# A change to a kernel

A Trainium2 kernel in raw Bass. Each change is traced through the code before it is run; then its result is given, and at the end why.

## The inputs

From the reference program:

~~~python
kernel_name = 'mk_gnn_resnorm_d2_gnn_r8_790b30'
~~~

The reference program's inputs, by name, type and shape:

~~~text
x: float32 [1250, 1024]
src: int32 [20000]
dst: int32 [20000]
L0_gnn_W_self0: float32 [1024, 1024]
L0_gnn_W_neigh0: float32 [1024, 1024]
L0_gnn_b0: float32 [1024]
L0_gnn_W_self1: float32 [1024, 1024]
L0_gnn_W_neigh1: float32 [1024, 1024]
L0_gnn_b1: float32 [1024]
L1_gnn_W: float32 [1024, 1024]
L1_gnn_b: float32 [1024]
~~~

## The kernel

This version passes the check below. Parts that the changes do not touch are left out, as marked.

~~~python
from contextlib import ExitStack
import concourse.bass as bass
from concourse import mybir
P = 128
PSUM_COLS = 512
WINDOW = 48
NO_NODE = 4095
SKIP = 1 << 22
KEY_SHIFT = 2048
EPS = 1e-5
F32 = mybir.dt.float32
F32R = mybir.dt.float32r
I32 = mybir.dt.int32
ACT = mybir.ActivationFunctionType
ALU = mybir.AluOpType
AX_X = mybir.AxisListType.X
def build(nc, x, src, dst, w_self0, w_neigh0, b0, w_self1, w_neigh1, b1, w_gcn, b_gcn, out):
    N, D = x.shape
    E = src.shape[0]
    NT = -(-N // P)
    LAST = N - (NT - 1) * P
    KD = D // P
    NC = D // PSUM_COLS
    EP = 125
    EC = E // EP
    BATCH = EC // NT
    SLOTS = 2
    PAIRS = NT // SLOTS
    BLOCK = NT * P
    CELLS = NT * P * BLOCK
    HALO = EC + 2 * WINDOW
    PAIR_KEYS = BLOCK // EC
    ZEROS = 2 * P
    KEY_LOAD = 1000
    assert E == EP * EC and EC % NT == 0 and NT % SLOTS == 0 and KD % SLOTS == 0
    assert E % KEY_LOAD == 0 and KEY_LOAD % PAIR_KEYS == 0 and KEY_LOAD <= D
    assert BATCH * WINDOW <= BLOCK and N < KEY_SHIFT - 1 and SKIP > CELLS
# ... lines 38 to 43 stand in the diff
            return ctx.enter_context(nc.sbuf_tensor(name, shape, dt))
        def sem(name):
            return ctx.enter_context(nc.semaphore(name))
        def dram(name, shape, dt=F32):
            return nc.dram_tensor(name, shape, dt, kind="Internal").ap()
# ... lines 49 to 54 stand in the diff
        u_hi = sb("u_hi", [P, NT, D], F32R)
        u_lo = sb("u_lo", [P, NT, D], F32R)
        w_hi = sb("w_hi", [P, KD, D], F32R)
        w_lo = sb("w_lo", [P, KD, D], F32R)
        xt_hi = sb("xt_hi", [P, SLOTS, D], F32R)
        xt_lo = sb("xt_lo", [P, SLOTS, D], F32R)
        adj = sb("adj", [P, SLOTS, BLOCK], F32R)
        ones = sb("ones", [P, 2], F32R)
        xin = sb("xin", [P, SLOTS, D], F32)
        raw = sb("raw", [P, SLOTS, D], F32)
        outb = sb("outb", [P, SLOTS, D], F32)
        bias = sb("bias", [P, D], F32)
        zeros = sb("zeros", [P, ZEROS], F32)
        ident = sb("ident", [P, P], F32)
        key = sb("key", [P, HALO], F32)
# ... lines 70 to 75 stand in the diff
        mult_slot = sb("mult_slot", [P, SLOTS, BATCH], F32)
        bad = sb("bad", [P, 4], F32)
        flag = sb("flag", [P, 2], I32)
        dinv = sb("dinv", [P, NT], F32)
        degc = sb("degc", [P, SLOTS], F32)
        dsum = sb("dsum", [P, NT], F32)
        dpart = sb("dpart", [P, SLOTS, NT], F32)
        dsqrt = sb("dsqrt", [P, NT], F32)
        dscale = sb("dscale", [P, NT], F32)
# ... lines 85 to 100 stand in the diff
        edges_in = sem("edges_in")
        halo_set = sem("halo_set")
        ident_zero = sem("ident_zero")
        ident_ready = sem("ident_ready")
        ones_ready = sem("ones_ready")
# ... lines 106 to 111 stand in the diff
        flag_ready = sem("flag_ready")
        keys_out = sem("keys_out")
        keys_in = sem("keys_in")
        keys_used = sem("keys_used")
        pair_eq = sem("pair_eq")
        pair_sum = sem("pair_sum")
        same = sem("same")
        batch_ready = sem("batch_ready")
        batch_copied = sem("batch_copied")
# ... lines 121 to 127 stand in the diff
        xt_turned = sem("xt_turned")
        xt_hi_done = sem("xt_hi_done")
        xt_lo_done = sem("xt_lo_done")
        w_hi_done = sem("w_hi_done")
        w_lo_done = sem("w_lo_done")
        w_used = sem("w_used")
        acc_full = sem("acc_full")
        acc_free = sem("acc_free")
        u_hi_done = sem("u_hi_done")
        u_lo_done = sem("u_lo_done")
        res_done = sem("res_done")
        deg_step = sem("deg_step")
        dsum_zero = sem("dsum_zero")
# ... lines 141 to 159 stand in the diff
        def rows(t):
            return LAST if isinstance(t, int) and t == NT - 1 else P
        def tiles(eng, body):
            with eng.Fori(0, PAIRS - 1) as i:
                for s in range(SLOTS):
# ... lines 165 to 170 stand in the diff
            return buf[:, :, bass.ds(c * P, P)]
        block = ctx.enter_context(nc.Block())
# ... lines 173 to 195 stand in the diff
                    sp.wait_ge(dsum_part, NT)
# ... lines 197 to 261 stand in the diff
                            sp.wait_ge(scattered[s], 16 * EC // SLOTS)
# ... lines 263 to 269 stand in the diff
            for s in range(SLOTS):
                sp.wait_ge(stored[s], 16 * ((STORE[GCN_AGG] + 1) * PAIRS + 1))
        @block.gpsimd
        def _(pool):
            nc.gpsimd.memset(e_dst[0:EP, :], NO_NODE).then_inc(halo_set, 1)
            nc.gpsimd.memset(e_src[0:EP, :], NO_NODE).then_inc(halo_set, 1)
# ... lines 276 to 280 left out
            pool.wait_ge(zeros_ready, 1)
            def clear(table, done):
# ... lines 283 to 289 stand in the diff
                    if scattered_before or not isinstance(i, int):
# ... lines 291 to 297 stand in the diff
                    for j in range(BATCH):
                        pool.indirect_dma_start(
                            table, bass.IndirectOffsetOnAxis(ap=idx_slot[0:EP, s, j:j + 1], axis=0),
                            mult_slot[0:EP, s, j:j + 1], None, bounds_check=CELLS - 1, oob_is_err=False,
                        ).then_inc(scattered[s], 16)
                for s in range(SLOTS):
                    batch(0, s)
# ... lines 305 to 310 stand in the diff
                pool.dma_start(keys_scr.rearrange("(p c) -> p c", c=EC), key[0:EP, WINDOW:WINDOW + EC]).then_inc(keys_out, 16)
                pool.wait_ge(keys_out, 16)
                spread = keys_scr.rearrange("(n k) -> n k", k=KEY_LOAD)
                with pool.Fori(0, E // KEY_LOAD) as n:
# ... lines 315 to 328 stand in the diff
                    act.wait_ge(wt_turned, c + 1)
# ... lines 330 to 344 stand in the diff
                elif q == SELF1:
                    act.wait_ge(res_done, t + 1)
                elif q == MEAN0:
                    act.wait_ge(relu_done, t + 1)
                else:
                    act.wait_ge(norm_done, (0 if q == MEAN1 else NT) + t + 1)
                n = rows(t) if q == GCN_AGG else P
                act.dma_start(results[q][bass.ds(t * P, n), :], outb[0:n, s, :]).then_inc(stored[s], 16)
            def evict(q, t, s):
                if q in (NEIGH0, NEIGH1):
                    act.wait_ge(acc_full, q * NT + t + 1)
                    nc.scalar.activation(row(u_hi, t), acc[:, s, :], ACT.Copy).then_inc(u_hi_done, 1)
                elif q == GCN_LIN:
                    act.wait_ge(acc_free, SLOTS + q * NT + t + 1)
                    nc.scalar.activation(row(u_hi, t), outb[:, s, :], ACT.Copy, scale=dscale[:, bass.ds(t, 1)]
                                         ).then_inc(u_hi_done, 1)
                else:
                    if q in (MEAN1, GCN_AGG):
                        act.wait_ge(mv_done, (0 if q == MEAN1 else NT) + t + 1)
                        nc.scalar.activation(std[:, s:s + 1], mv[:, s, 1:2], ACT.Sqrt, bias=eps[:, 0:1]).then_inc(std_done, 1)
                    store(q, t, s)
# ... lines 366 to 388 stand in the diff
                dve.wait_ge(xt_hi_done, l * NT + t + 1)
                nc.vector.tensor_tensor(xt_lo[:, s, :], turned[:, :], xt_hi[:, s, :].bitcast(F32), ALU.subtract
                                        ).then_inc(xt_lo_done, 1)
            def split_lo(l, c, s):
                dve.wait_ge(w_hi_done, l * KD + c + 1)
                if l == LIN[GCN_LIN]:
# ... lines 395 to 401 stand in the diff
                def then_next(ins):
                    steps[0] += 1
                    ins.then_inc(prep, 1)
# ... lines 405 to 418 stand in the diff
                for index, r_hi, r_lo, s_hi, s_lo in ((idx_in, dst_hi, dst_lo, src_hi, src_lo),
                                                      (idx_out, src_hi, src_lo, dst_hi, dst_lo)):
                    at = index[0:EP, :]
                    then_next(nc.vector.scalar_tensor_tensor(at, s_hi, float(P), r_lo, ALU.mult, ALU.add))
                    then_next(nc.vector.scalar_tensor_tensor(at, s_lo, float(BLOCK), at, ALU.mult, ALU.add))
                    then_next(nc.vector.scalar_tensor_tensor(at, r_hi, float(P * BLOCK), at, ALU.mult, ALU.add))
                dve.wait_ge(bad_summed, 1)
# ... lines 426 to 431 stand in the diff
                            c = n * (KEY_LOAD // PAIR_KEYS) + m
                            eq = adj[0:EP, 1, :].rearrange("p (e k) -> p e k", k=PAIR_KEYS)
                            mine = key[0:EP, own].unsqueeze(2).broadcast_to([EP, EC, PAIR_KEYS])
                            all_of = bias[0:EP, bass.ds(m * PAIR_KEYS, PAIR_KEYS)].unsqueeze(1).broadcast_to([EP, EC, PAIR_KEYS])
# ... lines 436 to 448 stand in the diff
                own = key[0:EP, bass.ds(b * BATCH + WINDOW, BATCH)].unsqueeze(2).broadcast_to([EP, BATCH, WINDOW])
                for k, (first, found) in enumerate(((0, before), (WINDOW + 1, behind))):
                    near = windows(key[0:EP, bass.ds(b * BATCH + first, BATCH)])
                    nc.vector.tensor_tensor(eq, own, near, ALU.is_equal).then_inc(same, 1)
                    dve.wait_ge(same, b * STEPS + 2 * k + 1)
                    nc.vector.tensor_reduce(found, eq.bitcast(F32), AX_X, ALU.add).then_inc(same, 1)
                    dve.wait_ge(same, b * STEPS + 2 * k + 2)
                nc.vector.scalar_tensor_tensor(times, before, 1.0, behind, ALU.add, ALU.add).then_inc(same, 1)
                nc.vector.tensor_scalar(skip, before, 0.0, float(SKIP), ALU.is_gt, ALU.mult).then_inc(same, 1)
                dve.wait_ge(same, b * STEPS + 6)
# ... lines 459 to 464 stand in the diff
                return bass.AP(tensor=ap.tensor, offset=ap.offset, ap=[*ap.ap, [1, WINDOW]])
            def degrees(t, s):
                nc.vector.tensor_scalar(degc[:, s:s + 1], count[:, s, 0:1], 1.0, None, ALU.max).then_inc(deg_step, 1)
                dve.wait_ge(deg_step, 2 * t + 1)
                nc.vector.reciprocal(dinv[:, bass.ds(t, 1)], degc[:, s:s + 1]).then_inc(deg_step, 1)
# ... lines 470 to 472 left out
                nc.vector.tensor_tensor(dsum[:, :], dsum[:, :], dpart[:, s, :], ALU.add).then_inc(dsum_done, 1)
                dve.wait_ge(dsum_done, t + 1)
                dve.wait_ge(deg_step, 2 * t + 2)
            def norm(q, t, s):
                n = (0 if q == MEAN1 else NT) + t + 1
                for c in range(NC):
                    nc.vector.bn_stats(stats[:, s, c, :], outb[:, s, c * PSUM_COLS:(c + 1) * PSUM_COLS]).then_inc(stats_done, 1)
# ... lines 480 to 490 stand in the diff
                    dve.wait_ge(u_hi_done, (0 if q == NEIGH0 else NT) + t + 1)
                    nc.vector.tensor_tensor(row(u_lo, t), acc[:, s, :], row(u_hi, t).bitcast(F32), ALU.subtract).then_inc(acc_free, 1)
                    return
                dve.wait_ge(acc_full, q * NT + t + 1)
                if q in STORE:
                    dve.wait_ge(stored[s], 16 * (STORE[q] * PAIRS + pair + 1))
                elif q == GCN_LIN:
                    dve.wait_ge(stored[s], 16 * ((STORE[MEAN1] + 1) * PAIRS + 1))
                if q in biases:
                    dve.wait_ge(bias_full, 16 * (list(biases).index(q) + 1))
# ... lines 501 to 555 stand in the diff
                    if q in AGG and q + 1 in LIN and chunk is not None:
# ... lines 557 to 574 stand in the diff
                ins.then_inc(wt_turned, 1)
# ... lines 576 to 589 stand in the diff
                    for a, right in ((left[0], w_hi), (left[0], w_lo), (left[1], w_hi)):
                        for n in range(NC):
                            cols = slice(n * PSUM_COLS, (n + 1) * PSUM_COLS)
                            ins = nc.tensor.matmul(acc[:, s, cols], a, right[:, k, cols], start=(k == 0 and right is w_hi and a is left[0]),
                                                   stop=(k == KD - 1 and a is left[1]))
                    if k == KD - 1:
                        ins.then_inc(acc_full, 1)
                    elif s == SLOTS - 1:
                        ins.then_inc(w_used, 1)
            def aggregate(q, t, pair, s, chunk, exact):
                def typed(ap):
# ... lines 601 to 611 stand in the diff
                        nc.tensor.matmul(count[:, s, 0:2], a, typed(ones[0:n_k, :]), start=(k == 0), stop=(k == NT - 1))
                    for part in (u_hi, u_lo):
                        for n in range(NC):
                            cols = slice(n * PSUM_COLS, (n + 1) * PSUM_COLS)
                            ins = nc.tensor.matmul(acc[:, s, cols], a, typed(part[0:n_k, k, cols]),
                                                   start=(k == 0 and part is u_hi), stop=(k == NT - 1 and part is u_lo))
                ins.then_inc(acc_full, 1)
# ... lines 619 to 621 left out
            pe.wait_ge(ones_ready, 2)
            turn_tile(NEIGH0, 0, 0, 0)
            pe.wait_ge(bad_ready, 1)
            nc.tensor.matmul(count[0:1, 0, 0:1], bad[0:EP, 0:1], ones_f[0:EP, :], start=True, stop=True).then_inc(bad_summed, 1)
            for q in range(8):
                if q in LIN:
                    tiles(pe, lambda t, pair, s, chunk, q=q: linear(q, t, pair, s))
                    continue
# ... lines 630 to 637 stand in the diff
                    tiles(pe, lambda t, pair, s, chunk, q=q: aggregate(q, t, pair, s, chunk, False))
# ... lines 639 to 656 left out
~~~

## The check

Each version is built for the chip and then run in the instruction-level simulator with its race detector on. The run must end, and the outputs must be finite and agree with the reference within bounds. A version can fail by a data race, a semaphore race, a deadlock, NaN or inf, wrong values, a read of memory that it has not written, or a refusal by the build. The simulator fills memory that was never written with NaN and refuses most reads of bytes that still belong to an earlier tile. The race detector takes semaphore waits and drains, with what follows from them, as order. Queue order serves between TensorE's matmuls and transposes, except in the row-tile case below; on another engine it does not order a compute instruction's write after an earlier compute instruction's read, whatever the distance. It also counts as data races, when nothing orders them, two engines on one PSUM bank and 32-partition quadrant, reads included; two matmuls from different row tiles of one tiling mode into one bank and quadrant; and two Pool instructions in which different Q7 cores both read or both write the same 16 partitions, the cores being counted from each operand's start partition. A wait on an engine's compute instruction covers its earlier compute instructions. Most reads of SBUF or PSUM bytes last written under another tensor's name are refused, padding included.

## Change 1, to the kernel above

~~~diff
--- before.py
+++ after.py
@@ -38,6 +38,8 @@
     NEIGH0, SELF0, MEAN0, NEIGH1, SELF1, MEAN1, GCN_LIN, GCN_AGG = range(8)
     LIN = {NEIGH0: 0, SELF0: 1, NEIGH1: 2, SELF1: 3, GCN_LIN: 4}
     AGG = {MEAN0: 0, MEAN1: 1, GCN_AGG: 2}
+    TURN = {NEIGH0: 0, NEIGH1: 1, GCN_LIN: 2}
+    XIN = {NEIGH0: 0, MEAN0: 1, NEIGH1: 2, SELF1: 3, MEAN1: 4, GCN_LIN: 5, GCN_AGG: 6}
     STORE = {SELF0: 0, MEAN0: 1, SELF1: 2, MEAN1: 3, GCN_AGG: 4}
     with ExitStack() as ctx:
         def sb(name, shape, dt):
@@ -49,6 +51,8 @@
         self_scr = dram("self_scr", [NT * P, D])
         h_scr = dram("h_scr", [NT * P, D])
         y_scr = dram("y_scr", [NT * P, D])
+        xt_hi_scr = dram("xt_hi_scr", [NT * P, D])
+        xt_lo_scr = dram("xt_lo_scr", [NT * P, D])
         keys_scr = dram("keys_scr", [E])
         adj_in = dram("adj_in", [CELLS, 1])
         adj_out = dram("adj_out", [CELLS, 1])
@@ -70,6 +74,8 @@
         idx_in = sb("idx_in", [P, EC], I32)
         idx_out = sb("idx_out", [P, EC], I32)
         mult = sb("mult", [P, EC], F32)
+        loops = sb("loops", [P, EC], F32)
+        ones_nt = sb("ones_nt", [P, NT], F32)
         pairs = sb("pairs", [P, EC], F32)
         repeat = sb("repeat", [P, 4, BATCH], F32)
         idx_slot = sb("idx_slot", [P, SLOTS, BATCH], I32)
@@ -85,16 +91,18 @@
         stats = sb("stats", [P, SLOTS, NC, 6], F32)
         mv = sb("mv", [P, SLOTS, 2], F32)
         std = sb("std", [P, SLOTS], F32)
+        var = sb("var", [P, SLOTS], F32)
         rstd = sb("rstd", [P, SLOTS], F32)
         eps = sb("eps", [P, 1], F32)
         scrap_dve = sb("scrap_dve", [P, 1], F32)
         scrap_pool = sb("scrap_pool", [P, 1], F32)
         ones_f = sb("ones_f", [P, 1], F32)
-        e_dst = outb[:, 0, 0:HALO].bitcast(I32)
-        e_src = outb[:, 0, HALO:2 * HALO].bitcast(I32)
-        part = [outb[:, 1, i * EC:(i + 1) * EC].bitcast(I32) for i in range(4)]
-        sums = [outb[:, 0, 2 * HALO + i * EC:2 * HALO + (i + 1) * EC] for i in range(2)]
-        assert 2 * HALO + 2 * EC <= D and 4 * EC <= D
+        e_dst = bias[:, 0:HALO].bitcast(I32)
+        e_src = bias[:, HALO:2 * HALO].bitcast(I32)
+        e_part = [*(bias[:, 2 * HALO + i * EC:2 * HALO + (i + 1) * EC].bitcast(I32) for i in range(3)), mult[:, :].bitcast(I32)]
+        falls, long = (idx[:, :].bitcast(F32) for idx in (idx_in, idx_out))
+        assert 2 * HALO + 3 * EC <= D
+        raw_slots = [raw[:, 0, :], raw[:, 1, :], outb[:, 0, :], outb[:, 1, :]]
         acc = ctx.enter_context(nc.psum_tensor("acc", [P, SLOTS, D], F32))
         turned = ctx.enter_context(nc.psum_tensor("turned", [P, D], F32))
         count = ctx.enter_context(nc.psum_tensor("count", [P, SLOTS, PSUM_COLS], F32))
@@ -106,6 +114,7 @@
         zeros_ready = sem("zeros_ready")
         cleared_in = sem("cleared_in")
         cleared_out = sem("cleared_out")
+        diagonal_set = sem("diagonal_set")
         prep = sem("prep")
         bad_ready = sem("bad_ready")
         bad_summed = sem("bad_summed")
@@ -121,7 +130,9 @@
         scattered = [sem(f"scattered{s}") for s in range(SLOTS)]
         wt_turned = sem("wt_turned")
         xin_full = [sem(f"xin_full{s}") for s in range(SLOTS)]
-        raw_full = [sem(f"raw_full{s}") for s in range(SLOTS)]
+        raw_full = [sem(f"raw_full{s}") for s in range(2 * SLOTS)]
+        xt_stored = [sem(f"xt_stored{s}") for s in range(SLOTS)]
+        xt_full = [sem(f"xt_full{s}") for s in range(SLOTS)]
         adj_full = [sem(f"adj_full{s}") for s in range(SLOTS)]
         stored = [sem(f"stored{s}") for s in range(SLOTS)]
         bias_full = sem("bias_full")
@@ -141,19 +152,16 @@
         dsum_part = sem("dsum_part")
         dsum_done = sem("dsum_done")
         dsqrt_done = sem("dsqrt_done")
-        dscale_done = sem("dscale_done")
+        dscale_step = sem("dscale_step")
         relu_done = sem("relu_done")
-        loop_added = sem("loop_added")
-        z_done = sem("z_done")
         stats_done = sem("stats_done")
         mv_done = sem("mv_done")
         std_done = sem("std_done")
-        rstd_done = sem("rstd_done")
+        rstd_step = sem("rstd_step")
         norm_done = sem("norm_done")
         eps_ready = sem("eps_ready")
-        sources = {NEIGH0: x, SELF0: x, MEAN0: self_scr, NEIGH1: h_scr, SELF1: h_scr, MEAN1: self_scr,
-                   GCN_LIN: y_scr, GCN_AGG: y_scr}
-        made_by = {MEAN0: SELF0, NEIGH1: MEAN0, SELF1: MEAN0, MEAN1: SELF1, GCN_LIN: MEAN1, GCN_AGG: MEAN1}
+        sources = {NEIGH0: x, MEAN0: self_scr, NEIGH1: h_scr, SELF1: x, MEAN1: self_scr, GCN_LIN: y_scr, GCN_AGG: y_scr}
+        made_by = {MEAN0: SELF0, NEIGH1: MEAN0, MEAN1: SELF1, GCN_LIN: MEAN1, GCN_AGG: MEAN1}
         results = {SELF0: self_scr, MEAN0: h_scr, SELF1: self_scr, MEAN1: y_scr, GCN_AGG: out}
         weights = [w_neigh0, w_self0, w_neigh1, w_self1, w_gcn]
         biases = {SELF0: b0, SELF1: b1, GCN_LIN: b_gcn}
@@ -165,6 +173,15 @@
                     body(i * SLOTS + s, i, s, i * SLOTS + s)
             for s in range(SLOTS):
                 body(NT - SLOTS + s, PAIRS - 1, s, None)
+        def raw_slot(l, c):
+            return c % (2 * SLOTS) if l in (LIN[NEIGH0], LIN[SELF0], LIN[SELF1]) else c % SLOTS
+        def raw_count(l, c):
+            before = sum(raw_slot(m, d) == raw_slot(l, c) for m in range(l) for d in range(KD))
+            return before + sum(raw_slot(l, d) == raw_slot(l, c) for d in range(c + 1))
+        def raw_wait(l, c, s):
+            if isinstance(c, int):
+                return 16 * raw_count(l, c)
+            return 16 * raw_count(l, s) + 8 * (c - s)
         def row(buf, t):
             return buf[:, bass.ds(t, 1), :].rearrange("p a d -> p (a d)")
         def turned_part(buf, c):
@@ -173,23 +190,41 @@
         @block.sync
         def _(sp):
             def load_weights(l, c, s):
-                if l == LIN[GCN_LIN] and isinstance(c, int) and c < SLOTS:
-                    sp.wait_ge(res_done, NT - SLOTS + s + 1)
-                elif l > 0 or c >= SLOTS:
+                if not isinstance(c, int):
                     sp.wait_ge(w_lo_done, l * KD + c - SLOTS + 1)
-                sp.dma_start(raw[:, s, :], weights[l][bass.ds(c * P, P), :]).then_inc(raw_full[s], 16)
+                elif raw_slot(l, c) >= SLOTS and c < 2 * SLOTS:
+                    if l == LIN[SELF0]:
+                        sp.wait_ge(w_lo_done, LIN[SELF0] * KD)
+                    elif l == LIN[SELF1]:
+                        sp.wait_ge(stored[s % SLOTS], 16 * ((STORE[MEAN0] + 1) * PAIRS + 1))
+                elif raw_count(l, c) > 1:
+                    chunks = [m * KD + d for m in range(l + 1) for d in range(KD)
+                              if m * KD + d < l * KD + c and raw_slot(m, d) == raw_slot(l, c)]
+                    sp.wait_ge(w_lo_done, chunks[-1] + 1)
+                slot = s if not isinstance(c, int) else raw_slot(l, c)
+                sp.dma_start(raw_slots[slot], weights[l][bass.ds(c * P, P), :]).then_inc(raw_full[slot], 16)
             def load_tile(q, t, pair, s):
-                before, t_before = (q, t - SLOTS) if not isinstance(t, int) or t >= SLOTS else (q - 1, NT - SLOTS + s)
-                if before == GCN_AGG:
-                    sp.wait_ge(z_done, t_before + 1)
-                elif before in LIN:
-                    sp.wait_ge(xt_turned, LIN[before] * NT + t_before + 1)
+                before, t_before = q, t - SLOTS
+                if isinstance(t, int) and t < SLOTS:
+                    before = next((p for p in XIN if XIN[p] == XIN[q] - 1), None)
+                    t_before = NT - SLOTS + s
+                if before in TURN:
+                    sp.wait_ge(xt_turned, TURN[before] * NT + t_before + 1)
+                elif before == SELF1:
+                    sp.wait_ge(res_done, t_before + 1)
                 elif before in AGG:
                     sp.wait_ge(acc_free, SLOTS + before * NT + t_before + 1)
                 if q in made_by:
                     sp.wait_ge(stored[s], 16 * (STORE[made_by[q]] * PAIRS + pair + 2))
                 n = rows(t) if sources[q] is x else P
                 sp.dma_start(xin[0:n, s, :], sources[q][bass.ds(t * P, n), :]).then_inc(xin_full[s], 16)
+            def load_turned(q, t, s):
+                sp.wait_ge(acc_full, q * NT + t - SLOTS + 1)
+                if isinstance(t, int) and t < SLOTS:
+                    for b in range(SLOTS):
+                        sp.wait_ge(xt_stored[b], 16 + 32 * (TURN[q - 1] + 1) * PAIRS)
+                for scr, buf in ((xt_hi_scr, xt_hi), (xt_lo_scr, xt_lo)):
+                    sp.dma_start(buf[:, s, :].bitcast(F32), scr[bass.ds(t * P, P), :]).then_inc(xt_full[s], 16)
             def load_adj(q, t, s):
                 if isinstance(t, int) and t < SLOTS and q != MEAN0:
                     sp.wait_ge(acc_full, ({MEAN1: MEAN0, GCN_AGG: MEAN1}[q] + 1) * NT)
@@ -197,65 +232,48 @@
                 table = (adj_out if q == GCN_AGG else adj_in).rearrange("(a p b) o -> a p (b o)", p=P, b=BLOCK)
                 sp.dma_start(adj[:, s, :].bitcast(F32), table[bass.ds(t, 1), :, :].rearrange("a p b -> (a p) b")
                              ).then_inc(adj_full[s], 16)
-            def load_residual(t, s):
-                if isinstance(t, int) and t < SLOTS:
-                    sp.wait_ge(w_lo_done, (LIN[SELF1] + 1) * KD)
-                else:
-                    sp.wait_ge(res_done, t - SLOTS + 1)
-                n = rows(t)
-                sp.dma_start(raw[0:n, s, :], x[bass.ds(t * P, n), :]).then_inc(raw_full[s], 16)
             def load_bias(q):
                 if q == SELF0:
                     sp.wait_ge(flag_ready, 2)
                 else:
                     sp.wait_ge(acc_free, SLOTS + ({SELF1: SELF0, GCN_LIN: SELF1}[q] + 1) * NT)
                 sp.dma_start(bias[:, :], biases[q].rearrange("(a d) -> a d", a=1).broadcast_to([P, D])).then_inc(bias_full, 16)
-            def first_tiles(q):
-                for s in range(SLOTS):
-                    load_tile(q, s, 0, s)
-                    if q in AGG:
-                        load_adj(q, s, s)
-                        if q + 1 in LIN:
-                            load_weights(LIN[q + 1], s, s)
-                    if q == SELF1:
-                        load_residual(s, s)
+            def tile(q, t, pair, s):
+                if q in XIN:
+                    load_tile(q, t, pair, s)
+                if q in (SELF0, SELF1):
+                    load_turned(q, t, s)
+                if q in AGG:
+                    load_adj(q, t, s)
+                    if q + 1 in LIN and not (isinstance(t, int) and t >= KD):
+                        load_weights(LIN[q + 1], t, s)
             def other_tiles(q):
-                def body(t, pair, s):
-                    load_tile(q, t, pair, s)
-                    if q in AGG:
-                        load_adj(q, t, s)
-                        if q + 1 in LIN and not isinstance(t, int):
-                            load_weights(LIN[q + 1], t, s)
-                    if q == SELF1:
-                        load_residual(t, s)
                 with sp.Fori(1, PAIRS - 1) as i:
                     for s in range(SLOTS):
-                        body(i * SLOTS + s, i, s)
+                        tile(q, i * SLOTS + s, i, s)
                 for s in range(SLOTS):
-                    body(NT - SLOTS + s, PAIRS - 1, s)
+                    tile(q, NT - SLOTS + s, PAIRS - 1, s)
+            load_tile(NEIGH0, 0, 0, 0)
+            for c in range(2 * SLOTS):
+                load_weights(0, c, c)
             sp.wait_ge(halo_set, 2)
             for ids, where in ((dst, e_dst), (src, e_src)):
                 grid = ids.rearrange("(p c) -> p c", c=EC)
                 sp.dma_start(where[0:EP, WINDOW:WINDOW + EC], grid).then_inc(edges_in, 16)
                 sp.dma_start(where[1:EP, 0:WINDOW], grid[0:EP - 1, EC - WINDOW:EC]).then_inc(edges_in, 16)
                 sp.dma_start(where[0:EP - 1, WINDOW + EC:HALO], grid[1:EP, 0:WINDOW]).then_inc(edges_in, 16)
-            load_tile(NEIGH0, 0, 0, 0)
-            for c in range(KD):
-                load_weights(0, c, c % SLOTS)
-                if c == 1:
-                    load_tile(NEIGH0, 1, 0, 1)
+            for c in range(2 * SLOTS, KD):
+                load_weights(0, c, c)
+            load_tile(NEIGH0, 1, 0, 1)
             other_tiles(NEIGH0)
             for q in range(1, 8):
                 if q in LIN and q - 1 in LIN:
-                    for c in range(SLOTS):
+                    for c in range(2 * SLOTS):
                         load_weights(LIN[q], c, c)
-                    for s in range(SLOTS):
-                        load_tile(q, s, 0, s)
-                    for c in range(SLOTS, KD):
-                        load_weights(LIN[q], c, c % SLOTS)
-                    if q == SELF1:
-                        for s in range(SLOTS):
-                            load_residual(s, s)
+                    tile(q, 0, 0, 0)
+                    for c in range(2 * SLOTS, KD):
+                        load_weights(LIN[q], c, c)
+                    tile(q, 1, 0, 1)
                 else:
                     if q == MEAN0:
                         for s in range(SLOTS):
@@ -263,7 +281,8 @@
                     if q == GCN_AGG:
                         for s in range(SLOTS):
                             sp.wait_ge(scattered[s], 16 * EC)
-                    first_tiles(q)
+                    for s in range(SLOTS):
+                        tile(q, s, 0, s)
                 if q in biases:
                     load_bias(q)
                 other_tiles(q)
@@ -283,7 +302,7 @@
                 blocks = table.rearrange("(a p b) o -> a p (b o)", p=P, b=BLOCK)
                 for a in range(NT):
                     pool.dma_start(blocks[a].rearrange("p (c z) -> p c z", z=ZEROS), zeros[:, :].unsqueeze(1).broadcast_to([P, BLOCK // ZEROS, ZEROS])).then_inc(done, 16)
-            def scatter(table, cleared, index, scattered_before):
+            def scatter(table, cleared, index, counts, scattered_before):
                 def batch(i, s):
                     b = i * SLOTS + s
                     pool.wait_ge(batch_ready, b + 1)
@@ -291,7 +310,7 @@
                         pool.wait_ge(scattered[s], (i + scattered_before * PAIRS) * (16 * BATCH))
                     cols = bass.ds(b * BATCH, BATCH)
                     nc.gpsimd.tensor_copy(idx_slot[0:EP, s, :], index[0:EP, cols]).then_inc(batch_copied, 1)
-                    nc.gpsimd.tensor_copy(mult_slot[0:EP, s, :], mult[0:EP, cols]).then_inc(batch_copied, 1)
+                    nc.gpsimd.tensor_copy(mult_slot[0:EP, s, :], counts[0:EP, cols]).then_inc(batch_copied, 1)
                     pool.wait_ge(cleared, 16 * NT)
                     pool.wait_ge(batch_copied, (b + 1 + scattered_before * NT) * 2)
                     nc.gpsimd.tensor_tensor(scrap_pool[0:EP, :], mult_slot[0:EP, s, 0:1], mult_slot[0:EP, s, 0:1], ALU.add)
@@ -305,6 +324,9 @@
                 with pool.Fori(1, PAIRS) as i:
                     for s in range(SLOTS):
                         batch(i, s)
+            pool.wait_ge(ones_ready, 3)
+            pool.wait_ge(raw_full[raw_slot(0, KD - 1)], raw_wait(0, KD - 1, 0))
+            clear(adj_in, cleared_in)
             pool.wait_ge(flag_ready, 1)
             general = pool.value_load(flag[0:1, 0:1], min_val=0, max_val=1)
             with pool.If(general > 0):
@@ -315,14 +337,21 @@
                     pool.wait_ge(keys_used, n * (KEY_LOAD // PAIR_KEYS) + 1)
                     pool.dma_start(bias[0:EP, 0:KEY_LOAD], spread[bass.ds(n, 1), :].broadcast_to([EP, KEY_LOAD])
                                    ).then_inc(keys_in, 16)
-            clear(adj_in, cleared_in)
-            scatter(adj_in, cleared_in, idx_in, 0)
+            scatter(adj_in, cleared_in, idx_in, mult, 0)
             clear(adj_out, cleared_out)
-            scatter(adj_out, cleared_out, idx_out, 1)
+            pool.wait_ge(cleared_out, 16 * NT)
+            diagonal = bass.AP(tensor=adj_out.tensor, offset=0, ap=[[BLOCK + 1, P], [P * BLOCK + P, NT]])
+            pool.dma_start(diagonal, ones_nt[:, :], allow_slow_non_contiguous=True).then_inc(diagonal_set, 16)
+            pool.wait_ge(diagonal_set, 16)
+            scatter(adj_out, cleared_out, idx_out, loops, 1)
         @block.scalar
         def _(act):
             def turn_hi(l, t, s):
                 act.wait_ge(xt_turned, l * NT + t + 1)
+                if l < TURN[GCN_LIN]:
+                    act.wait_ge(xt_stored[s], 16 + 32 * l * PAIRS + 16 * (t - s))
+                else:
+                    act.wait_ge(xt_stored[s], 16 + 32 * TURN[GCN_LIN] * PAIRS)
                 nc.scalar.activation(xt_hi[:, s, :], turned[:, :], ACT.Copy).then_inc(xt_hi_done, 1)
             def split_hi(l, c, s):
                 if l == LIN[GCN_LIN]:
@@ -330,15 +359,19 @@
                     nc.scalar.activation(turned_part(w_hi, c), turned[:, :].rearrange("p (k o) -> p k o", k=KD), ACT.Copy
                                          ).then_inc(w_hi_done, 1)
                     return
-                act.wait_ge(raw_full[s], 16 * ((l * KD + c) // SLOTS + 1) if isinstance(c, int)
-                            else 8 * (l * KD + c - s) + 16)
+                slot = raw_slot(l, c) if isinstance(c, int) else s
+                act.wait_ge(raw_full[slot], raw_wait(l, c, s))
                 if l == LIN[NEIGH1]:
                     act.wait_ge(acc_full, (SELF0 + 1) * NT)
                 elif l > 0 and c < KD - 1:
                     act.wait_ge(w_used, (l * PAIRS - 1) * (KD - 1) + c + 1)
                 elif l > 0:
                     act.wait_ge(acc_full, {LIN[SELF0]: SELF0, LIN[SELF1]: SELF1}[l] * NT)
-                nc.scalar.activation(row(w_hi, c), raw[:, s, :], ACT.Copy).then_inc(w_hi_done, 1)
+                nc.scalar.activation(row(w_hi, c), raw_slots[slot], ACT.Copy).then_inc(w_hi_done, 1)
+            def store_turned(l, t, s):
+                act.wait_ge(xt_lo_done, l * NT + t + 1)
+                for scr, buf in ((xt_hi_scr, xt_hi), (xt_lo_scr, xt_lo)):
+                    act.dma_start(scr[bass.ds(t * P, P), :], buf[:, s, :].bitcast(F32)).then_inc(xt_stored[s], 16)
             def store(q, t, s):
                 if q == SELF0:
                     act.wait_ge(acc_free, SLOTS + q * NT + t + 1)
@@ -366,23 +399,29 @@
             act.wait_ge(eps_ready, 1)
             turn_hi(0, 0, 0)
             for c in range(KD):
-                split_hi(0, c, c % SLOTS)
+                split_hi(0, c, c)
+            store_turned(0, 0, 0)
             for q in range(8):
                 def body(t, pair, s, chunk, q=q):
-                    if q in LIN and not (isinstance(t, int) and t == NT - 1):
-                        turn_hi(LIN[q], t + 1, 1 - s)
-                    elif isinstance(t, int) and t == NT - 1 and q + 1 in LIN:
-                        turn_hi(LIN[q + 1], 0, 0)
-                        if q in LIN:
-                            for c in range(KD):
-                                split_hi(LIN[q + 1], c, c % SLOTS)
+                    last = isinstance(t, int) and t == NT - 1
+                    if q in TURN and not last:
+                        turn_hi(TURN[q], t + 1, 1 - s)
+                    elif last and q + 1 in TURN:
+                        turn_hi(TURN[q + 1], 0, 0)
+                    elif last and q + 1 in LIN:
+                        for c in range(KD):
+                            split_hi(LIN[q + 1], c, c)
                     evict(q, t, s)
+                    if q in (NEIGH0, NEIGH1) and not last:
+                        store_turned(TURN[q], t + 1, 1 - s)
+                    elif last and q + 1 == NEIGH1:
+                        store_turned(TURN[q + 1], 0, 0)
                     if q in AGG and q + 1 in LIN and chunk is not None:
                         split_hi(LIN[q + 1], chunk, s)
                 tiles(act, body)
                 if q == MEAN0:
-                    act.wait_ge(dsum_done, NT)
-                    nc.scalar.activation(dsqrt[:, :], dsum[:, :], ACT.Sqrt, bias=1.0).then_inc(dsqrt_done, 1)
+                    act.wait_ge(dscale_step, 1)
+                    nc.scalar.activation(dsqrt[:, :], dsum[:, :], ACT.Sqrt).then_inc(dsqrt_done, 1)
         @block.vector
         def _(dve):
             def turn_lo(l, t, s):
@@ -395,7 +434,8 @@
                     nc.vector.tensor_tensor(turned_part(w_lo, c), turned[:, :].rearrange("p (k o) -> p k o", k=KD),
                                             turned_part(w_hi, c).bitcast(F32), ALU.subtract).then_inc(w_lo_done, 1)
                 else:
-                    nc.vector.tensor_tensor(row(w_lo, c), raw[:, s, :], row(w_hi, c).bitcast(F32), ALU.subtract
+                    slot = raw_slot(l, c) if isinstance(c, int) else s
+                    nc.vector.tensor_tensor(row(w_lo, c), raw_slots[slot], row(w_hi, c).bitcast(F32), ALU.subtract
                                             ).then_inc(w_lo_done, 1)
             def edge_list():
                 steps = [0]
@@ -405,14 +445,15 @@
                     dve.wait_ge(prep, steps[0])
                 dve.wait_ge(edges_in, 16 * 6)
                 own = slice(WINDOW, WINDOW + EC)
-                dst_hi, dst_lo, src_hi, src_lo = (p[0:EP, :] for p in part)
+                dst_hi, dst_lo, src_hi, src_lo = (p[0:EP, :] for p in e_part)
                 nc.vector.scalar_tensor_tensor(key[0:EP, :], e_dst[0:EP, :], float(KEY_SHIFT), e_src[0:EP, :],
                                                ALU.mult, ALU.add)
-                falls, long = (v[0:EP, :] for v in sums)
-                nc.vector.tensor_tensor(falls, e_dst[0:EP, WINDOW + 1:WINDOW + 1 + EC], e_dst[0:EP, own], ALU.is_lt)
-                then_next(nc.vector.tensor_tensor(long, e_dst[0:EP, 2 * WINDOW:2 * WINDOW + EC], e_dst[0:EP, own], ALU.is_le))
-                then_next(nc.vector.tensor_tensor(falls, falls, long, ALU.add))
-                nc.vector.tensor_reduce(bad[0:EP, 0:1], falls, AX_X, ALU.add).then_inc(bad_ready, 1)
+                nc.vector.tensor_tensor(falls[0:EP, :], e_dst[0:EP, WINDOW + 1:WINDOW + 1 + EC], e_dst[0:EP, own], ALU.is_lt)
+                then_next(nc.vector.tensor_tensor(long[0:EP, :], e_dst[0:EP, 2 * WINDOW:2 * WINDOW + EC], e_dst[0:EP, own], ALU.is_le))
+                then_next(nc.vector.tensor_tensor(falls[0:EP, :], falls[0:EP, :], long[0:EP, :], ALU.add))
+                nc.vector.tensor_tensor(loops[0:EP, :], e_dst[0:EP, own], e_src[0:EP, own], ALU.is_equal)
+                then_next(nc.vector.tensor_reduce(bad[0:EP, 0:1], falls[0:EP, :], AX_X, ALU.add))
+                nc.vector.memset(bad[0:EP, 2:3], 0.0).then_inc(bad_ready, 1)
                 for ids, hi, lo in ((e_dst, dst_hi, dst_lo), (e_src, src_hi, src_lo)):
                     nc.vector.tensor_scalar(hi, ids[0:EP, own], 7, None, ALU.logical_shift_right)
                     then_next(nc.vector.tensor_scalar(lo, ids[0:EP, own], P - 1, None, ALU.bitwise_and))
@@ -426,6 +467,7 @@
                 nc.vector.tensor_scalar(flag[0:1, 0:1], count[0:1, 0, 0:1], 0.0, None, ALU.is_gt).then_inc(flag_ready, 1)
                 dve.wait_ge(flag_ready, 1)
                 general = dve.value_load(flag[0:1, 0:1], min_val=0, max_val=1)
+                found = outb[0:EP, 0, 0:EC]
                 with dve.If(general > 0):
                     with dve.Fori(0, E // KEY_LOAD) as n:
                         with dve.Fori(0, KEY_LOAD // PAIR_KEYS) as m:
@@ -436,13 +478,13 @@
                             dve.wait_ge(keys_in, (n + 1) * 16)
                             nc.vector.tensor_tensor(eq, mine, all_of, ALU.is_equal).then_inc(keys_used, 1)
                             dve.wait_ge(keys_used, c + 2)
-                            nc.vector.tensor_reduce(sums[0][0:EP, :], eq.bitcast(F32), AX_X, ALU.add).then_inc(pair_eq, 1)
+                            nc.vector.tensor_reduce(found, eq.bitcast(F32), AX_X, ALU.add).then_inc(pair_eq, 1)
                             dve.wait_ge(pair_eq, c + 1)
-                            nc.vector.tensor_tensor(pairs[0:EP, :], pairs[0:EP, :], sums[0][0:EP, :], ALU.add).then_inc(pair_sum, 1)
+                            nc.vector.tensor_tensor(pairs[0:EP, :], pairs[0:EP, :], found, ALU.add).then_inc(pair_sum, 1)
                             dve.wait_ge(pair_sum, c + 1)
                 nc.vector.memset(bad[0:EP, 1:2], 0.0).then_inc(flag_ready, 1)
             def repeats(b):
-                STEPS = 8
+                STEPS = 9
                 cols = bass.ds(b * BATCH, BATCH)
                 before, behind, times, skip = (repeat[0:EP, k, :] for k in range(4))
                 eq = adj[0:EP, 1, 0:BATCH * WINDOW].rearrange("p (c w) -> p c w", w=WINDOW)
@@ -459,6 +501,8 @@
                 nc.vector.tensor_tensor(mult[0:EP, cols], times, pairs[0:EP, cols], ALU.max).then_inc(same, 1)
                 nc.vector.tensor_tensor(idx_out[0:EP, cols], idx_out[0:EP, cols], skip, ALU.add).then_inc(same, 1)
                 dve.wait_ge(same, b * STEPS + 8)
+                nc.vector.tensor_tensor(loops[0:EP, cols], loops[0:EP, cols], mult[0:EP, cols], ALU.add).then_inc(same, 1)
+                dve.wait_ge(same, b * STEPS + 9)
                 nc.vector.tensor_tensor(idx_in[0:EP, cols], idx_in[0:EP, cols], skip, ALU.add).then_inc(batch_ready, 1)
                 dve.wait_ge(batch_ready, b + 1)
             def windows(ap):
@@ -480,11 +524,23 @@
                 dve.wait_ge(stats_done, n * NC)
                 nc.vector.memset(scrap_dve[:, :], 0.0)
                 nc.vector.bn_aggr(mv[:, s, :], stats[:, s, :, :]).then_inc(mv_done, 1)
+                dve.wait_ge(mv_done, n)
+                nc.vector.tensor_scalar(var[:, s:s + 1], mv[:, s, 1:2], EPS, None, ALU.add).then_inc(rstd_step, 1)
                 dve.wait_ge(std_done, n)
-                nc.vector.reciprocal(rstd[:, s:s + 1], std[:, s:s + 1]).then_inc(rstd_done, 1)
-                dve.wait_ge(rstd_done, n)
+                nc.vector.reciprocal(rstd[:, s:s + 1], std[:, s:s + 1]).then_inc(rstd_step, 1)
+                newton(rstd[:, s:s + 1], var[:, s:s + 1], std[:, s:s + 1], rstd_step, n * 6 - 4)
                 nc.vector.tensor_scalar(outb[:, s, :], outb[:, s, :], mv[:, s, 0:1], rstd[:, s:s + 1], ALU.subtract, ALU.mult
                                         ).then_inc(norm_done, 1)
+            def newton(root, value, spare, step, done):
+                dve.wait_ge(step, done)
+                nc.vector.tensor_tensor(spare, root, root, ALU.mult).then_inc(step, 1)
+                dve.wait_ge(step, done + 1)
+                nc.vector.tensor_tensor(spare, spare, value, ALU.mult).then_inc(step, 1)
+                dve.wait_ge(step, done + 2)
+                nc.vector.tensor_scalar(spare, spare, -0.5, 1.5, ALU.mult, ALU.add).then_inc(step, 1)
+                dve.wait_ge(step, done + 3)
+                nc.vector.tensor_tensor(root, root, spare, ALU.mult).then_inc(step, 1)
+                dve.wait_ge(step, done + 4)
             def evict(q, t, pair, s):
                 z = outb[:, s, :]
                 if q in (NEIGH0, NEIGH1):
@@ -501,55 +557,50 @@
                     nc.vector.tensor_tensor(z, acc[:, s, :], bias[:, :], ALU.add).then_inc(acc_free, 1)
                 if q == SELF1:
                     dve.wait_ge(acc_free, SLOTS + q * NT + t + 1)
-                    dve.wait_ge(raw_full[s], 16 * ((LIN[SELF1] + 1) * KD // SLOTS + pair + 1))
-                    nc.vector.tensor_tensor(z, z, raw[:, s, :], ALU.add).then_inc(res_done, 1)
+                    dve.wait_ge(xin_full[s], 16 * (XIN[q] * PAIRS + pair + 1))
+                    nc.vector.tensor_tensor(z, z, xin[:, s, :], ALU.add).then_inc(res_done, 1)
                 elif q == GCN_LIN:
                     dve.wait_ge(u_hi_done, 2 * NT + t + 1)
                     nc.vector.scalar_tensor_tensor(row(u_lo, t), z, dscale[:, bass.ds(t, 1)], row(u_hi, t).bitcast(F32),
                                                    ALU.mult, ALU.subtract).then_inc(u_lo_done, 1)
-                elif q in (MEAN0, MEAN1):
+                elif q in AGG:
                     if q == MEAN0:
                         degrees(t, s)
-                    dve.wait_ge(xin_full[s], 16 * (q * PAIRS + pair + 1))
-                    nc.vector.scalar_tensor_tensor(z, acc[:, s, :], dinv[:, bass.ds(t, 1)], xin[:, s, :], ALU.mult, ALU.add
+                    scale = dscale if q == GCN_AGG else dinv
+                    dve.wait_ge(xin_full[s], 16 * (XIN[q] * PAIRS + pair + 1))
+                    nc.vector.scalar_tensor_tensor(z, acc[:, s, :], scale[:, bass.ds(t, 1)], xin[:, s, :], ALU.mult, ALU.add
                                                    ).then_inc(acc_free, 1)
                     dve.wait_ge(acc_free, SLOTS + q * NT + t + 1)
                     if q == MEAN0:
                         nc.vector.tensor_scalar(z, z, 0.0, None, ALU.max).then_inc(relu_done, 1)
                     else:
                         norm(q, t, s)
-                elif q == GCN_AGG:
-                    nc.vector.tensor_tensor(z, acc[:, s, :], row(u_hi, t).bitcast(F32), ALU.add).then_inc(acc_free, 1)
-                    dve.wait_ge(acc_free, SLOTS + q * NT + t + 1)
-                    nc.vector.tensor_tensor(z, z, row(u_lo, t).bitcast(F32), ALU.add).then_inc(loop_added, 1)
-                    dve.wait_ge(loop_added, t + 1)
-                    dve.wait_ge(xin_full[s], 16 * (q * PAIRS + pair + 1))
-                    nc.vector.scalar_tensor_tensor(z, z, dscale[:, bass.ds(t, 1)], xin[:, s, :], ALU.mult, ALU.add).then_inc(z_done, 1)
-                    dve.wait_ge(z_done, t + 1)
-                    norm(q, t, s)
             nc.vector.memset(eps[:, :], EPS).then_inc(eps_ready, 1)
             nc.vector.memset(ones[:, :].bitcast(F32), 1.0).then_inc(ones_ready, 1)
             nc.vector.memset(ones_f[:, :], 1.0).then_inc(ones_ready, 1)
+            nc.vector.memset(ones_nt[:, :], 1.0).then_inc(ones_ready, 1)
             nc.vector.memset(dsum[:, :], 0.0).then_inc(dsum_zero, 1)
             nc.vector.memset(pairs[:, :], 0.0).then_inc(keys_used, 1)
             for s in range(SLOTS):
                 nc.vector.memset(degc[:, s:s + 1], 0.0).then_inc(acc_free, 1)
                 nc.vector.memset(std[:, s:s + 1], 0.0).then_inc(stored[s], 16)
+                nc.vector.memset(rstd[:, s:s + 1], 0.0).then_inc(xt_stored[s], 16)
             dve.wait_ge(dsum_zero, 1)
             dve.wait_ge(keys_used, 1)
             turn_lo(0, 0, 0)
             for c in range(KD):
-                split_lo(0, c, c % SLOTS)
+                split_lo(0, c, c)
             edge_list()
             for q in range(8):
                 def body(t, pair, s, chunk, q=q):
-                    if q in LIN and not (isinstance(t, int) and t == NT - 1):
-                        turn_lo(LIN[q], t + 1, 1 - s)
-                    elif isinstance(t, int) and t == NT - 1 and q + 1 in LIN:
-                        turn_lo(LIN[q + 1], 0, 0)
-                        if q in LIN:
-                            for c in range(KD):
-                                split_lo(LIN[q + 1], c, c % SLOTS)
+                    last = isinstance(t, int) and t == NT - 1
+                    if q in TURN and not last:
+                        turn_lo(TURN[q], t + 1, 1 - s)
+                    elif last and q + 1 in TURN:
+                        turn_lo(TURN[q + 1], 0, 0)
+                    elif last and q + 1 in LIN:
+                        for c in range(KD):
+                            split_lo(LIN[q + 1], c, c)
                     if q == NEIGH0:
                         repeats(t)
                     evict(q, t, pair, s)
@@ -557,18 +608,19 @@
                         split_lo(LIN[q + 1], chunk, s)
                 tiles(dve, body)
                 if q == MEAN0:
+                    nc.vector.tensor_scalar(dsum[:, :], dsum[:, :], 1.0, None, ALU.add).then_inc(dscale_step, 1)
                     dve.wait_ge(dsqrt_done, 1)
-                    nc.vector.reciprocal(dscale[:, :], dsqrt[:, :]).then_inc(dscale_done, 1)
-                    dve.wait_ge(dscale_done, 1)
+                    nc.vector.reciprocal(dscale[:, :], dsqrt[:, :]).then_inc(dscale_step, 1)
+                    newton(dscale[:, :], dsum[:, :], dsqrt[:, :], dscale_step, 2)
         @block.tensor
         def _(pe):
             def turn_tile(q, t, pair, s):
-                pe.wait_ge(xin_full[s], 16 * (q * PAIRS + pair + 1))
+                pe.wait_ge(xin_full[s], 16 * (XIN[q] * PAIRS + pair + 1))
                 for k in range(KD):
                     ins = nc.tensor.transpose(turned[:, k * P:(k + 1) * P], xin[:, s, k * P:(k + 1) * P], ident[:, :])
                 ins.then_inc(xt_turned, 1)
             def turn_weights(c, s):
-                pe.wait_ge(raw_full[s], 8 * (LIN[GCN_LIN] * KD + c - s) + 16 * (PAIRS + 1))
+                pe.wait_ge(raw_full[s], raw_wait(LIN[GCN_LIN], c, s))
                 pe.wait_ge(w_lo_done, LIN[GCN_LIN] * KD + c)
                 for k in range(KD):
                     ins = nc.tensor.transpose(turned[:, k * P:(k + 1) * P], raw[:, s, k * P:(k + 1) * P], ident[:, :])
@@ -576,14 +628,14 @@
             def linear(q, t, pair, s):
                 l = LIN[q]
                 last = isinstance(t, int) and t == NT - 1
-                pe.wait_ge(xt_lo_done, l * NT + t + 1)
+                if q in TURN:
+                    pe.wait_ge(xt_lo_done, TURN[q] * NT + t + 1)
+                else:
+                    pe.wait_ge(xt_full[s], 32 * ((0 if q == SELF0 else PAIRS) + pair + 1))
                 pe.wait_ge(acc_free, q * NT + t + 1)
                 for k in range(KD):
-                    if k == KD // 2:
-                        if not last:
-                            turn_tile(q, t + 1, pair + s, 1 - s)
-                        elif q + 1 in LIN:
-                            turn_tile(q + 1, 0, 0, 0)
+                    if k == KD // 2 and q in TURN and not last:
+                        turn_tile(q, t + 1, pair + s, 1 - s)
                     if s == 0:
                         pe.wait_ge(w_lo_done, l * KD + (k + 1 if l != LIN[GCN_LIN] else KD))
                     left = [part[:, s, k * P:(k + 1) * P] for part in (xt_hi, xt_lo)]
@@ -601,11 +653,13 @@
                     return ap.bitcast(F32) if exact else ap
                 pe.wait_ge(acc_free, q * NT + t + 1)
                 pe.wait_ge(adj_full[s], 16 * (AGG[q] * PAIRS + pair + 1))
-                if isinstance(t, int) and t == NT - 1 and q + 1 in LIN:
-                    if q == MEAN1:
-                        pe.wait_ge(w_lo_done, (LIN[GCN_LIN] + 1) * KD)
-                    turn_tile(q + 1, 0, 0, 0)
                 for k in range(NT):
+                    if k == NT // 2 and isinstance(t, int) and t == NT - 1 and q + 1 in LIN:
+                        if q == MEAN1:
+                            pe.wait_ge(w_lo_done, (LIN[GCN_LIN] + 1) * KD)
+                        turn_tile(q + 1, 0, 0, 0)
+                    if q == GCN_AGG and s == 0:
+                        pe.wait_ge(u_lo_done, k + 1)
                     n_k = rows(k)
                     a = typed(adj[0:n_k, s, k * P:(k + 1) * P])
                     if q == MEAN0:
@@ -630,8 +684,6 @@
                 if q == MEAN0:
                     pe.wait_ge(flag_ready, 2)
                     general = pe.value_load(flag[0:1, 0:1], min_val=0, max_val=1)
-                if q == GCN_AGG:
-                    pe.wait_ge(u_lo_done, NT)
                 with pe.If(general > 0):
                     tiles(pe, lambda t, pair, s, chunk, q=q: aggregate(q, t, pair, s, chunk, True))
                 with pe.Else():
~~~

### Trace

1. Inventory of the diff, in order.
- TURN and XIN number the transposed passes and the xin-loading passes; xt_hi_scr and xt_lo_scr are new DRAM buffers.
- SBUF gains loops [P,EC], ones_nt [P,NT] and var [P,2]. The edge scratch moves from outb to bias, mult, idx_in and idx_out.
- raw_slots spans raw and outb; raw_full gets four semaphores; xt_stored, xt_full, diagonal_set, dscale_step and rstd_step are new; loop_added and z_done go.
- SP: new load_weights, load_tile and load_turned; load_residual goes.
- Pool: adj_in is cleared earlier, adj_out gets a diagonal of ones, and the second scatter uses loops.
- ACT: store_turned, xt_stored waits, a new body order. DVE: loops, Newton steps, GCN_AGG without the explicit self term. PE: SELF passes read reloaded xt, turns move to k == NT // 2, and u_lo_done is waited per k.

2. Sizes. acc, turned and count fill PSUM: 2D*4 + D*4 + 4096 bytes = 16 KiB gives D = 1024, KD = 8, NC = 2. Aggregate chunks 0..NT-3 must cover KD weight chunks, so NT = 10, PAIRS = 5, BLOCK = 1280. EC = E // EP = 20000 // 125 = 160 fits the asserts: 1280//160 = 8 divides 1000, and 2*256+480 = 992 <= 1024.
SBUF in bytes: u 81920, w 65536, xt 16384, adj 10240, xin, raw and outb 24576, bias 4096: 202752. zeros, ident and key add 2560; idx, mult, pairs and loops 3200; the rest is about 1 KB plus padding. Near 209.6 KB against about 212,800 bytes. It fits, with the new bytes about 700.

3. Do weight slots repeat safely? For l = 0, c = 0..3 need no wait, since outb has no earlier user now that e_dst is in bias. c = 4 has raw_count 2 and waits w_lo_done >= 1; c = 7 waits 4. For l = 1, c = 0 waits 5 and c = 2 (outb slot 0) waits 8. l = 2 has count 5 in slot 0, and a register c gives 80 + 8*(c-s), one load per two chunks. l = 3, c = 0 waits 23 (l = 2, c = 6); c = 2 waits stored[0] >= 176, which is 16 initial plus five SELF0 and five MEAN0 stores. l = 4 starts after w_lo_done >= 29. The counts agree.

4. Does `found = outb[0:EP, 0, 0:EC]` race with weights? DVE finishes its l = 0 reads of outb and waits on later prep increments before `found` is written; ACT's reads precede w_hi_done, which split_lo waited on. The l = 1 load of outb waits only w_lo_done >= 8, which precedes edge_list. SP, however, has first issued load_tile(NEIGH0, 9), which waits xt_turned >= 8. That turn is inside PE tile 6, after acc_free >= 7, so after a DVE eviction behind edge_list. Ordered.

5. Edge scratch. `falls` and `long` are views of the idx tensors; the reduce that reads falls goes through then_next, and the idx writes come later. mult holds src_lo until the index steps, each waited. Pool overwrites bias only after flag_ready 1, and SP's load_bias waits flag_ready 2. `bad` is read by PE after the memset's bad_ready; that increment follows a waited reduce.

6. xt round trip. xt_stored starts at 16 and gains 32 per tile. turn_hi for t = 0 and 1 waits 16; for t = 2, s = 0 it waits 16+32 = 48, both stores of tile 0; for t = 8, 16+128. GCN_LIN waits 16+320 = 336, the final total. turn_lo follows through xt_hi_done. SELF0's load_turned at t = 0 waits acc_full >= 9 (tile 8, slot 0) and xt_stored >= 176 on both slots: all ten tiles stored. At t = 1 it waits 10. SELF1 waits 39 and 336. xt_full is awaited at 32*(pair+1), then 32*(5+pair+1), always both copies. Layer 1's first store follows a turn on PE behind every SELF0 xt_full wait, so the DRAM rewrite follows the reads.

7. Is there a cycle at NEIGH0's end? SP loads weights 0..3, then tile(SELF0,0), then weights 4..7. ACT's body at t = 9 wants all eight, but store_turned for tile 9 was issued in body t = 8, and acc_full 9 needs only tile 8. SP passes. Pool's wait `raw_full[3] >= 32` needs SP's chunk 7, which needs halo_set from Pool's earlier memsets. ACT's last split waits acc_full 10; PE tile 9 needs acc_free 10, the eviction of tile 7. No cycle.

8. xin order. Passes with XIN load five per slot. MEAN0's first loads wait xt_turned 9 and 10; NEIGH1's wait acc_free 31 and 32; SELF1 waits xt_turned; MEAN1 waits res_done 9 and 10; GCN_AGG waits GCN_LIN's turns. With z_done gone, GCN_AGG reuse waits acc_free, now incremented by the instruction that reads xin. SELF1's short last tile leaves older, written rows in xin.

9. Moved turns. At k = 5 of tile 9, PE writes turned, whose banks differ from acc. MEAN0's turn follows xt_lo_done 10 in NEIGH0; MEAN1's follows w_lo_done 40. xin for the next pass needs tile 8's eviction, already computable. GCN_AGG waits u_lo_done k+1 in every s = 0 tile, so tile 0 covers k = 0..9 and tile 1 follows it.

10. Diagonal. idx_out = r_hi*P*BLOCK + s_lo*BLOCK + s_hi*P + r_lo. For r = s that is lo*(BLOCK+1) + hi*(P*BLOCK+P), the AP's steps; the largest offset is 127*1281 + 9*163968 = 1638399 = CELLS-1. The DMA waits cleared_out 160 and the scatter waits diagonal_set; ones_nt is covered by ones_ready 3. A self edge scatters mult+1. repeats has increments 4, 6, 8, 9, matching STEPS = 9, and batch_ready follows. Padded source rows are excluded by n_k.

11. Newton. norm makes six increments: var, reciprocal, four steps; n*6-4 = 2 for n = 1, 8 for n = 2. ACT rewrites std[s] only after a later mv_done behind those waits. The formula root*(1.5 - 0.5*root²*value) refines 1/sqrt, with var+EPS as value. dscale_step runs 1, 2, then 6, and dsum already holds the plus one that the Sqrt bias gave. All operands are SBUF fp32.

12. New operands. Could the fp32r inputs loaded by DMA be refused? adj already reaches fp32r matmuls through `.bitcast(F32)` DMA, and the scratch values were rounded by the producers first. The keyword `allow_slow_non_contiguous` is a builder argument on which the Trainium skill does not say; nothing printed contradicts it. As the Trainium skill's DMA page states, only the full increment means data landed, and every new DMA wait uses full counts.

13. Weighing. No fault was found. The riskiest new access is the weight load into outb, closed by `sp.wait_ge(stored[s % SLOTS], ...)` for SELF1 and by the xt_turned chain for SELF0; next is the xt reload, closed by the xt_stored waits at 176 and 336. The forecast is that the version passes.

Verdict before the run: it passes the check (chance of passing: 82 in 100).

### Result

The version passed the check.

## Why change 1 passed

A near version failed with a data race:

~~~text
RaceCondition: Single-core race (core 0)
READ(dsum) without proper synchronization with prior op WRITE(dsum) which is DVE instruction #247, but this READ is only synchronized with DVE instructions through #246.
Prior Instruction I-2175 : DVE TensorScalarPtr out=[dt.float32@dsum_set:[[10, 128], [1, 10]]] in=[dt.float32@dsum_set:[[10, 128], [1, 10]], 1] op0=AluOpType.add reverse0=False op1=AluOpType.bypass reverse1=False apply_transpose=False is_tensor_scalar_addr=False is_scalar_tensor_tensor=False is_tensor_tensor_scan=False negate_second_output=False  update:S[dscale_step]++1
[cut]
~~~

From that version to this one:

~~~diff
--- before.py
+++ after.py
@@ -421,6 +421,6 @@
                 tiles(act, body)
                 if q == MEAN0:
-                    act.wait_ge(dsum_done, NT)
-                    nc.scalar.activation(dsqrt[:, :], dsum[:, :], ACT.Sqrt, bias=1.0).then_inc(dsqrt_done, 1)
+                    act.wait_ge(dscale_step, 1)
+                    nc.scalar.activation(dsqrt[:, :], dsum[:, :], ACT.Sqrt).then_inc(dsqrt_done, 1)
         @block.vector
         def _(dve):
~~~

The riskiest place is the new in-place update on DVE after MEAN0, `nc.vector.tensor_scalar(dsum[:, :], dsum[:, :], 1.0, None, ALU.add).then_inc(dscale_step, 1)`. ACT takes its square root from the same ten columns. `act.wait_ge(dscale_step, 1)` keeps this right, because that increment is the add's own completion.

The near version still waited `act.wait_ge(dsum_done, NT)`. That count of 10 is reached by the last sum, before the plus one. The message says so: the write is DVE instruction #247, with `update:S[dscale_step]++1`, and the read is ordered only through #246. The message as shown does not print the reader; the only lines that differ are ACT's wait and its Sqrt activation, which reads `dsum`, so that activation is the reader.

The near version also kept `bias=1.0`, so a read after the add would take the root of the sum plus two; the effect on the outputs was not run. Here the bias is gone and the one is counted once.

The older kernel had the same ACT lines safely, since nothing wrote `dsum` after its last sum. After the root, `dve.wait_ge(dsqrt_done, 1)` orders the reciprocal and the `newton` writes into `dsqrt`. The deciding rule, that a wait on an engine's compute instruction covers that instruction and the engine's earlier compute instructions but none of its later ones, comes from the stated check and the message.

On a chip. No chip run of this version is shown, and a pass in the simulator leaves that open.

The trace in hindsight. The forecast was right. Step 11 touched the deciding place: it saw that `dsum` already holds the plus one, and recounted `dscale_step` as 1, 2, then 6, which is correct. It did not name `act.wait_ge(dscale_step, 1)` as the line that orders ACT's read after the in-place add, and step 13 ranked the outb loads and the xt reload as riskiest instead. Step 12 left `allow_slow_non_contiguous` open, and the pass settles that the build takes it. NT = 10 from step 2 agrees with the ten columns in the message.

To carry over. When a change adds an in-place write to a buffer that another engine already reads, check that the reader's wait counts the new write and not the previous one, and that a constant moved into the buffer is removed from the reader.
